# Rework of the per-head mixing stage of the second block: double-buffered product slots, reduction shared between the Vector engine and GPSIMD, and the scratch allocation around it

A Trainium2 kernel in raw Bass, reviewed for correctness before it was run.

## The reference

~~~python
import numpy as np
import jax
import jax.numpy as jnp
def _softmax(x, axis=-1):
    return jax.nn.softmax(x, axis=axis)
def _gelu(x):
    return jax.nn.gelu(x, approximate=True)
def _silu(x):
    return jax.nn.silu(x)
def _sigmoid(x):
    return jax.nn.sigmoid(x)
def _layernorm(x, axis=-1, eps=1e-05):
    m = jnp.mean(x, axis=axis, keepdims=True)
    v = jnp.var(x, axis=axis, keepdims=True)
    return (x - m) / jnp.sqrt(v + eps)
def _scatter_add(tgt, idx, src, axis=0):
    return tgt.at[idx].add(src)
def _segment_sum(src, seg, n):
    return jax.ops.segment_sum(src, seg, n)
kernel_name = 'mk_decoder_preln_d1_seqx_r4_133749'
def setup_inputs(seed: int=0):
    np.random.seed(seed)
    _w = jnp.asarray
    def _rec_inputs():
        import jax
        import jax.numpy as jnp
        _rk = jax.random.key(seed)
        x = 0.0003765 + 1 * jax.random.normal(jax.random.fold_in(_rk, 1), (8, 256, 512), jnp.float32)
        _lenS = 256 - jax.random.randint(jax.random.fold_in(_rk, 7), (8,), 0, max(1, 256 // 4) + 1, jnp.int32)
        _lenS2 = 256 - jax.random.randint(jax.random.fold_in(_rk, 8), (8,), 0, max(1, 256 // 4) + 1, jnp.int32)
        _ctx_2048P = jax.random.normal(jax.random.fold_in(_rk, 11), (8, 16, 512), jnp.float32)
        _ctx_2048c = jax.random.dirichlet(jax.random.fold_in(_rk, 511), 0.3 * jnp.ones((16,), jnp.float32), (8, 256))
        _ctx_2048t = jnp.einsum('bsk,bkd->bsd', _ctx_2048c, _ctx_2048P)
        _ctx_2048t = _ctx_2048t * jax.lax.rsqrt(jnp.mean(jnp.square(_ctx_2048t)) + 1e-12) * 0.953939
        ctx_2048 = -0.000292821 + 1.00034 * (_ctx_2048t + 0.3 * jax.random.normal(jax.random.fold_in(_rk, 611), (8, 256, 512), jnp.float32))
        return (x, ctx_2048)
    x, ctx_2048 = _rec_inputs()
    def _L0_attn_setup():
        import jax, jax.numpy as jnp
        import numpy as np
        import math
        N_HEADS = 32
        N_GROUPS = 8
        D_HEAD = 64
        D_MODEL = 512
        def _rope(x):
            S, D = (x.shape[-2], x.shape[-1])
            inv_freq = 1.0 / 10000.0 ** (jnp.arange(0, D, 2, dtype=jnp.float32) / D)
            freqs = jnp.arange(S, dtype=jnp.float32)[:, None] * inv_freq[None, :]
            cos = jnp.repeat(jnp.cos(freqs), 2, axis=-1)
            sin = jnp.repeat(jnp.sin(freqs), 2, axis=-1)
            x2 = x.reshape(*x.shape[:-1], D // 2, 2)
            rot = jnp.stack([-x2[..., 1], x2[..., 0]], axis=-1).reshape(x.shape)
            return x * cos + rot * sin
        key = jax.random.key(seed)
        ks = jax.random.split(key, 6)
        hidden_states = jax.random.normal(ks[0], (2, 512, D_MODEL), dtype=jnp.float32)
        s = 0.02
        Wq = jax.random.normal(ks[1], (D_MODEL, N_HEADS * D_HEAD), dtype=jnp.float32) * s
        Wk = jax.random.normal(ks[2], (D_MODEL, N_GROUPS * D_HEAD), dtype=jnp.float32) * s
        Wv = jax.random.normal(ks[3], (D_MODEL, N_GROUPS * D_HEAD), dtype=jnp.float32) * s
        Wo = jax.random.normal(ks[4], (N_HEADS * D_HEAD, D_MODEL), dtype=jnp.float32) * s
        bo = jnp.zeros((D_MODEL,), dtype=jnp.float32)
        return {'hidden_states': hidden_states, 'Wq': Wq, 'Wk': Wk, 'Wv': Wv, 'Wo': Wo, 'bo': bo}
    _L0_attn_all = _L0_attn_setup()
    _L0_attn_in = {k: v for k, v in _L0_attn_all.items() if k in ('Wq', 'Wk', 'Wv', 'Wo', 'bo')}
    del _L0_attn_all
    def _L0_xattn_setup():
        import jax, jax.numpy as jnp
        import numpy as np
        key = jax.random.key(seed)
        k1, k2, k3, k4, k5 = jax.random.split(key, 5)
        B, D_MODEL, L = (2, 256, 512)
        HEAD_DIM = 8
        H = D_MODEL // HEAD_DIM
        return {'k': jax.random.normal(k1, (B, D_MODEL, L), dtype=jnp.float32), 'v': jax.random.normal(k2, (B, D_MODEL, L), dtype=jnp.float32), 'q': jax.random.normal(k3, (B, D_MODEL, L), dtype=jnp.float32), 'ssm_kernel': jax.random.normal(k4, (H, L), dtype=jnp.float32), 'D': jax.random.normal(k5, (H,), dtype=jnp.float32), 'head_dim': HEAD_DIM}
    _L0_xattn_all = _L0_xattn_setup()
    _L0_xattn_in = {k: v for k, v in _L0_xattn_all.items() if k in ('ssm_kernel', 'D')}
    del _L0_xattn_all
    def _L0_ffn_setup():
        import jax, jax.numpy as jnp
        import numpy as np
        GROUP_SIZE = 64
        def ternary_quant(w_fp32, g=GROUP_SIZE):
            w = w_fp32.astype(jnp.bfloat16)
            w_g = w.reshape(-1, g)
            scale = jnp.clip(jnp.mean(jnp.abs(w_g), axis=-1, keepdims=True), 1e-08, None)
            q = jnp.clip(jnp.round(w_g / scale), -1, 1)
            w_hat = (q * scale).reshape(w.shape)
            return w + jax.lax.stop_gradient(w_hat - w)
        def rms_norm(x):
            eps = jnp.finfo(x.dtype).eps.astype(jnp.float32)
            xf = x.astype(jnp.float32)
            inv = jax.lax.rsqrt(jnp.mean(xf * xf, axis=-1, keepdims=True) + eps)
            return (xf * inv).astype(x.dtype)
        key = jax.random.key(seed)
        k1, k2, k3 = jax.random.split(key, 3)
        B, S, D = (2, 512, 512)
        H = 4 * D
        x = jax.random.normal(k1, (B, S, D), dtype=jnp.float32).astype(jnp.bfloat16)
        w_gate_up = jax.random.normal(k2, (2 * H, D), dtype=jnp.float32) * 0.02
        w_proj = jax.random.normal(k3, (D, H), dtype=jnp.float32) * 0.02
        return {'x': x, 'w_gate_up': w_gate_up, 'w_proj': w_proj}
    _L0_ffn_all = _L0_ffn_setup()
    _L0_ffn_in = {k: v for k, v in _L0_ffn_all.items() if k in ('w_gate_up', 'w_proj')}
    del _L0_ffn_all
    return {'x': x, 'ctx_2048': ctx_2048, 'L0_attn_Wq': _L0_attn_in['Wq'], 'L0_attn_Wk': _L0_attn_in['Wk'], 'L0_attn_Wv': _L0_attn_in['Wv'], 'L0_attn_Wo': _L0_attn_in['Wo'], 'L0_attn_bo': _L0_attn_in['bo'], 'L0_xattn_ssm_kernel': _L0_xattn_in['ssm_kernel'], 'L0_xattn_D': _L0_xattn_in['D'], 'L0_ffn_w_gate_up': _L0_ffn_in['w_gate_up'], 'L0_ffn_w_proj': _L0_ffn_in['w_proj']}
def reference(x, ctx_2048, L0_attn_Wq, L0_attn_Wk, L0_attn_Wv, L0_attn_Wo, L0_attn_bo, L0_xattn_ssm_kernel, L0_xattn_D, L0_ffn_w_gate_up, L0_ffn_w_proj):
    import jax
    import jax.numpy as jnp
    def _L0_attn_ref(hidden_states, Wq, Wk, Wv, Wo, bo):
        import jax, jax.numpy as jnp
        import numpy as np
        import math
        N_HEADS = 32
        N_GROUPS = 8
        D_HEAD = 64
        D_MODEL = 512
        def _rope(x):
            S, D = (x.shape[-2], x.shape[-1])
            inv_freq = 1.0 / 10000.0 ** (jnp.arange(0, D, 2, dtype=jnp.float32) / D)
            freqs = jnp.arange(S, dtype=jnp.float32)[:, None] * inv_freq[None, :]
            cos = jnp.repeat(jnp.cos(freqs), 2, axis=-1)
            sin = jnp.repeat(jnp.sin(freqs), 2, axis=-1)
            x2 = x.reshape(*x.shape[:-1], D // 2, 2)
            rot = jnp.stack([-x2[..., 1], x2[..., 0]], axis=-1).reshape(x.shape)
            return x * cos + rot * sin
        N, S, _ = hidden_states.shape
        n_rep = N_HEADS // N_GROUPS
        q = (hidden_states @ Wq).reshape(N, S, N_HEADS, D_HEAD).transpose(0, 2, 1, 3)
        k = (hidden_states @ Wk).reshape(N, S, N_GROUPS, D_HEAD).transpose(0, 2, 1, 3)
        v = (hidden_states @ Wv).reshape(N, S, N_GROUPS, D_HEAD).transpose(0, 2, 1, 3)
        q = _rope(q)
        k = _rope(k)
        k = jnp.repeat(k, n_rep, axis=1)
        v = jnp.repeat(v, n_rep, axis=1)
        scores = jnp.einsum('bhsd,bhtd->bhst', q, k)
        slopes = 2.0 ** (-(jnp.arange(1, N_HEADS + 1, dtype=jnp.float32) * 8.0 / N_HEADS))
        pos = jnp.arange(S, dtype=jnp.float32)
        alibi = -jnp.abs(pos[:, None] - pos[None, :])[None] * slopes[:, None, None]
        scores = (scores + alibi[None]) / math.sqrt(D_HEAD)
        scores = 30.0 * jnp.tanh(scores / 30.0)
        causal = jnp.tril(jnp.ones((S, S), dtype=bool))
        scores = jnp.where(causal[None, None], scores, -jnp.inf)
        probs = jax.nn.softmax(scores, axis=-1)
        ctx = jnp.einsum('bhst,bhtd->bhsd', probs, v)
        ctx = ctx.transpose(0, 2, 1, 3).reshape(N, S, N_HEADS * D_HEAD)
        return ctx @ Wo + bo
    def _L0_xattn_ref(k, v, q, ssm_kernel, D, head_dim):
        import jax, jax.numpy as jnp
        import numpy as np
        B, HD, L = k.shape
        H = HD // head_dim
        fft_size = 2 * L
        k_ = k.reshape(B, H, head_dim, L)
        v_ = v.reshape(B, H, head_dim, L)
        q_ = q.reshape(B, H, head_dim, L)
        kv = jnp.einsum('bhil,bhjl->bijhl', k_, v_)
        kv_f = jnp.fft.rfft(kv, n=fft_size)
        kernel_f = jnp.fft.rfft(ssm_kernel, n=fft_size)
        y = jnp.fft.irfft(kv_f * kernel_f, n=fft_size)[..., :L]
        out = y + kv * D[None, None, None, :, None]
        out = jnp.einsum('bijhl,bhil->bjhl', out, q_)
        out = jnp.transpose(out, (0, 2, 1, 3)).reshape(B, H * head_dim, L)
        return out.astype(k.dtype)
    def _L0_ffn_ref(x, w_gate_up, w_proj):
        import jax, jax.numpy as jnp
        import numpy as np
        GROUP_SIZE = 64
        def ternary_quant(w_fp32, g=GROUP_SIZE):
            w = w_fp32.astype(jnp.bfloat16)
            w_g = w.reshape(-1, g)
            scale = jnp.clip(jnp.mean(jnp.abs(w_g), axis=-1, keepdims=True), 1e-08, None)
            q = jnp.clip(jnp.round(w_g / scale), -1, 1)
            w_hat = (q * scale).reshape(w.shape)
            return w + jax.lax.stop_gradient(w_hat - w)
        def rms_norm(x):
            eps = jnp.finfo(x.dtype).eps.astype(jnp.float32)
            xf = x.astype(jnp.float32)
            inv = jax.lax.rsqrt(jnp.mean(xf * xf, axis=-1, keepdims=True) + eps)
            return (xf * inv).astype(x.dtype)
        wq_gu = ternary_quant(w_gate_up)
        gu = jnp.einsum('bsd,hd->bsh', x, wq_gu)
        gate, up = jnp.split(gu, 2, axis=-1)
        h = jax.nn.silu(gate) * up
        hn = rms_norm(h)
        wq_p = ternary_quant(w_proj)
        return jnp.einsum('bsh,dh->bsd', hn, wq_p)
    x = x + _L0_attn_ref(_layernorm(x, axis=-1), L0_attn_Wq, L0_attn_Wk, L0_attn_Wv, L0_attn_Wo, L0_attn_bo)
    x = x + _L0_xattn_ref(ctx_2048, ctx_2048, _layernorm(x, axis=-1), L0_xattn_ssm_kernel, L0_xattn_D, 8)
    x = x + _L0_ffn_ref(_layernorm(x, axis=-1), L0_ffn_w_gate_up, L0_ffn_w_proj)
    return x
_drawn_inputs = setup_inputs
def setup_inputs(seed=0):
    import zlib
    import numpy as np
    out = dict(_drawn_inputs(seed))
    spreads = {'L0_attn_bo': (0.0, 0.1)}
    factors = {'L0_attn_Wq': 4.55, 'L0_attn_Wk': 4.544, 'L0_ffn_w_gate_up': 5.229, 'L0_ffn_w_proj': 5.222}
    for name, (base, spread) in spreads.items():
        noise = np.random.default_rng([zlib.crc32(name.encode()), seed]).standard_normal(out[name].shape)
        drawn = base * np.exp(spread * noise) if base else spread * noise
        out[name] = jnp.asarray(drawn.astype(out[name].dtype))
    for name, factor in factors.items():
        out[name] = (out[name] * factor).astype(out[name].dtype)
    return out
~~~

## The kernel before

This version passed the check below.

Parts that the change does not touch are left out, as marked.

~~~python
from contextlib import ExitStack
import concourse.bass as bass
import numpy as np
from concourse import mybir
F32 = mybir.dt.float32
F16 = mybir.dt.float16
BF16 = mybir.dt.bfloat16
I32 = mybir.dt.int32
ALU = mybir.AluOpType
ACT = mybir.ActivationFunctionType
AX_X = mybir.AxisListType.X
AX_XY = mybir.AxisListType.XY
ABSMAX = bass.bass_isa.ReduceOp.absmax
P = 128
B, S, D = 8, 256, 512
TT = S // P
DB = D // P
NH, NG, DH = 32, 8, 64
REP = NH // NG
QT, KT = NH // 2, NG // 2
KV = NG * DH
CB = NH * DH // P
CAUSAL = S + P
HM, HD = 32, 8
ND = HD // 2
NP = HD * ND + HD // 2
WRAP = HD + ND - 1
LB = D // P
HID = 4 * D
HB = HID // P
GROUP = 64
AHEAD = 4
WQT = (2 * HID * D + D * HID) // (P * 512) // B
GUT = 2 * HID // P // B
LN_EPS = 1e-5
RMS_EPS = float(np.finfo(np.float32).eps)
ACT_SCALE = 2.0 ** 8
W_TOP = 2.0 ** 13
QK_DOWN = 2.0 ** -16
V_DOWN = 2.0 ** -17
SQ = 32
Q_PIECES, O_PIECES = 4, 8
RING = 3
CAP = 30.0
SLOPES = [float(np.float32(2.0) ** np.float32(-(h + 1) * 8.0 / NH)) for h in range(NH)]
def decoder_layer(nc, x, ctx_pairs, wq, wk, wv, wo, bo, kern, dcoef, w_gu, w_p, rope_cos, rope_sin, dist, ident, out):
    x2_d = nc.dram_tensor("x2_scratch", (B * S, D), F32).ap()
    kpad_d = nc.dram_tensor("kernel_padded", (HM, P + D), F32).ap()
    guq_d = nc.dram_tensor("gate_up_ternary", (2 * HID, D), BF16).ap()
    pq_d = nc.dram_tensor("proj_ternary", (D, HID), BF16).ap()
# ... lines 51 to 57 left out
    with ExitStack() as stack:
        def sem(name):
            return stack.enter_context(nc.semaphore(name))
        def sb_in(where):
            return lambda name, shape, dt=F32: where.enter_context(nc.sbuf_tensor(name, shape, dt))
        sb = sb_in(stack)
        bank = stack.enter_context(nc.psum_tensor("bank", [P, 8, 512], F32))
# ... lines 65 to 69 left out
        exponent = sb("exponent", [P, 1])
        with ExitStack() as p1:
            sb1 = sb_in(p1)
            w_hi = sb1("w_hi", [P, DB, NH * DH + 2 * KV], F16)
# ... lines 74 to 92 left out
            rsumT = sb1("rsumT", [P, 2 * S])
            rinv = sb1("rinv", [P, 2 * S // SQ])
            ctx32 = sb1("ctx32", [P, 2, 2, S])
            wmax = sb1("wmax", [P, 4])
            wmax_piece = sb1("wmax_piece", [P, Q_PIECES + O_PIECES])
            wtop = sb1("wtop", [P, 4])
            wpow = sb1("wpow", [P, 4])
            winv = sb1("winv", [P, 4])
            wscale = sb1("wscale", [P, 4])
            cap_scale = sb1("cap_scale", [P, 1])
            dist_scale = sb1("dist_scale", [P, 1])
            undo_o = sb1("undo_o", [P, 1])
            dcol = sb1("dcol", [HM, 1])
            gsum = sb1("gsum", [P, WQT, 512 // GROUP])
            gscale = sb1("gscale", [P, WQT, 512 // GROUP], BF16)
            gthr = sb1("gthr", [P, WQT, 512 // GROUP])
            w_bf = sb1("w_bf", [P, WQT, 512], BF16)
            wffn = sb1("wffn", [P, WQT, 512])
        with ExitStack() as p2:
            sb2 = sb_in(p2)
            x2r = sb2("x2r", [P, B * TT, D])
            hbuf = sb2("hbuf", [P, 2 * TT, D])
            ln2_stats = sb2("ln2_stats", [P, B * TT, 6])
            ln2_mv = sb2("ln2_mv", [P, B * TT, 2])
            ln2_var = sb2("ln2_var", [P, B * TT])
            ln2_rstd = sb2("ln2_rstd", [P, B * TT])
            kv = sb2("kv", [P, 2, LB * B, NP])
            cpair = sb2("cpair", [P, AHEAD, LB * B, WRAP])
            toep = sb2("toep", [P, AHEAD, D])
            outT = sb2("outT", [P, LB, B, HM, HD])
            with ExitStack() as p2a:
                sb2a = sb_in(p2a)
                qT = sb2a("qT", [P, LB, B, HM, WRAP])
                prod = sb2a("prod", [P, LB * B, HD, HD])
                guT = sb2a("guT", [P, DB, 2 * HID], BF16)
                pT = sb2a("pT", [P, HB, D], BF16)
                sqsum = sb2a("sqsum", [P, 2, 2 * S])
                sumT = sb2a("sumT", [P, S])
                mean = sb2a("mean", [P, S // SQ])
                rms = sb2a("rms", [P, S // SQ])
                rmsT = sb2a("rmsT", [P, S])
                ones = sb2a("ones", [P, P])
            with ExitStack() as p3:
                sb3 = sb_in(p3)
                stage = hbuf[:, TT:, :].rearrange("p a d -> p (a d)").rearrange("p (l s) -> p l s", l=LB)
                h3_hi = sb3("h3_hi", [P, 2, DB, S], F16)
                h3_lo = sb3("h3_lo", [P, 2, DB, S], F16)
                silu = sb3("silu", [P, 2, 2 * S])
                hid = sb3("hid", [P, 2, HB, S])
                hn_hi = sb3("hn_hi", [P, HB, S], F16)
                square = toep[:, 0:2, :]
                hn_lo = kv[:].rearrange("p a c n -> p (a c n)").bitcast(F16)[:, 0:HB * S].rearrange("p (c s) -> p c s", c=HB)
        wq_raw = region_o[:].rearrange("p (k n) -> p k n", k=DB)
        wo_parts = region_o[:].bitcast(F16).rearrange("p (v c n) -> p v c n", v=2, c=CB)
        wo_hi, wo_lo = wo_parts[:, 0], wo_parts[:, 1]
        wk_raw = region_c[:, 0:DB * KV].rearrange("p (k n) -> p k n", k=DB)
        wv_raw = region_c[:, DB * KV:2 * DB * KV].rearrange("p (k n) -> p k n", k=DB)
        sc = region_c[:].rearrange("p (n h c) -> p n h c", n=3, h=REP)
        kpad = w_bf[0:HM].rearrange("p t n -> p (t n)").bitcast(F32)[:, 0:P + D]
        wffn_parts = wffn[:].rearrange("p t n -> p (t n)").bitcast(BF16).rearrange("p (v t n) -> p v t n", v=2, t=WQT)
        wo_raw = wffn[:, 0:4].rearrange("p (v c) n -> p v c n", v=2)
        w_by, w_ternary = wffn_parts[:, 0], wffn_parts[:, 1]
        I_K, I_V, I_Q, I_O = range(4)
        q_cols = [slice(c * (NH * DH // Q_PIECES), (c + 1) * (NH * DH // Q_PIECES)) for c in range(Q_PIECES)]
        o_rows = [slice(c * (CB // O_PIECES), (c + 1) * (CB // O_PIECES)) for c in range(O_PIECES)]
        k_cols, v_cols = slice(NH * DH, NH * DH + KV), slice(NH * DH + KV, NH * DH + 2 * KV)
        W_PIECES = {
            I_K: [(wk_raw, w_hi[:, :, k_cols], w_lo[:, :, k_cols])],
            I_V: [(wv_raw, w_hi[:, :, v_cols], w_lo[:, :, v_cols])],
            I_Q: [(wq_raw[:, :, c], w_hi[:, :, c], w_lo[:, :, c]) for c in q_cols],
            I_O: [(wo_raw[:, c % 2], wo_hi[:, rows, :], wo_lo[:, rows, :]) for c, rows in enumerate(o_rows)],
        }
        FIRST = {I_K: 0, I_V: 1, I_Q: 2, I_O: 2 + Q_PIECES}
        consts_in = sem("consts_in")
        ident_in = sem("ident_in")
        rope_in = sem("rope_in")
        kern_in = sem("kern_in")
        w_in = [sem(f"w_in{n}") for n in range(2 + Q_PIECES)]
# ... lines 171 to 211 left out
        masked = sem("masked")
        pv_filled = sem("pv_filled")
        sums_copied = sem("sums_copied")
        rsum_turned = sem("rsum_turned")
        rsum_inverted = sem("rsum_inverted")
        rsum_done = sem("rsum_done")
        ctx_hi_done = sem("ctx_hi_done")
        ctx_lo_done = sem("ctx_lo_done")
        pv_free = sem("pv_free")
        wo_filled = sem("wo_filled")
        wo_undone = sem("wo_undone")
        x2_ready = sem("x2_ready")
        x2_stored = sem("x2_stored")
        w_rounded = sem("w_rounded")
        quant_step = sem("quant_step")
        spread_done = sem("spread_done")
        quant_stored = sem("quant_stored")
        x2r_in = sem("x2r_in")
        tern_in = sem("tern_in")
        qT_free = sem("qT_free")
        h2_done = sem("h2_done")
        t2_filled = sem("t2_filled")
        qT_done = sem("qT_done")
        toep_in = [sem(f"toep_in{p}") for p in range(AHEAD)]
        kv_ready = sem("kv_ready")
        y_filled = sem("y_filled")
        y_free = sem("y_free")
        mix_done = sem("mix_done")
        ones_done = sem("ones_done")
        staged = sem("staged")
        to_filled = sem("to_filled")
        x3_done = sem("x3_done")
        h3_done = sem("h3_done")
        t3_filled = sem("t3_filled")
        h3_hi_done = sem("h3_hi_done")
        h3_lo_done = sem("h3_lo_done")
        up_filled = sem("up_filled")
        silu_done = sem("silu_done")
        hid_done = sem("hid_done")
        square_done = sem("square_done")
        sqsum_done = sem("sqsum_done")
        sum_filled = sem("sum_filled")
        sum_turned = sem("sum_turned")
        rms_turned = sem("rms_turned")
        mean_done = sem("mean_done")
        rms_done = sem("rms_done")
        hn_done = sem("hn_done")
        hn_hi_done = sem("hn_hi_done")
        hn_lo_done = sem("hn_lo_done")
        down_filled = sem("down_filled")
        y_done = sem("y_done")
        out_stored = sem("out_stored")
        N_ROPE, N_CONST = 2, 2
        QUANT_STORES = 16 * (1 + WQT - GUT)
        STEPS = NG + 2
        PREP_AT, TURN_AT = 0, 1
        WO_SCALED = O_PIECES // 2
        OUT_AT, TURN3_AT = 1, 4
        PLACED_K, PLACED_Q = 16 * 8, 16 * 4
        QUANT_STEPS = 11
        THRESHOLDS, DIGITS = 4, 8
        TURN = 512
        GU_TURNS = 2 * HID // TURN
        TURNS = GU_TURNS + HID // TURN
        K_BANK = 4
# ... lines 277 to 284 left out
        def _(sp):
# ... lines 286 to 321 left out
            def place(dst, src, v, done):
                for rows in (0, P // 2):
                    to, at = rows + (1 - v) * DH // 2, rows + v * DH // 2
                    sp.dma_start(dst[to:to + DH // 2], src[at:at + DH // 2]).then_inc(done, 16)
            def place_parts(b):
                sp.wait_ge(k_lo_done, 2 * (b + 1))
# ... lines 328 to 353 left out
            def load_head(h, p):
                src = bass.AP(kpad_d.tensor, h * (P + D) + 1, [[1, P], [1, D]])
                sp.dma_start(toep[:, p, :], src).then_inc(toep_in[p], 16)
                sp.dma_start(cpair[:, p], ctx_pairs[h]).then_inc(toep_in[p], 16)
            def turn_over(b):
# ... lines 359 to 363 left out
                load_ffn(b)
            with sp.Fori(1, B - 2) as b:
                turn_over(b)
                sp.wait_ge(t_filled, TT * (b + 2))
# ... lines 368 to 380 left out
            store_ffn(B - 1)
            sp.wait_ge(y_filled, 1)
            for h in range(2, AHEAD):
                load_head(h, h)
            with sp.Fori(0, HM // AHEAD - 1) as n:
                for p in range(AHEAD):
                    sp.wait_ge(y_filled, AHEAD * n + p + 1)
                    load_head(AHEAD * n + p + AHEAD, p)
            with sp.Fori(0, B) as b:
                sp.wait_ge(y_done, TT * (b + 1))
                sp.dma_start(out_t[b], x2r[:, bass.ds(TT * b, TT), :]).then_inc(out_stored, 16)
            sp.wait_ge(out_stored, 16 * B)
        @block.tensor
        def _(pe):
            def split_product(dst, pairs, first, last):
                n = len(pairs)
                for k, ((lh, ll), (rh, rl)) in enumerate(pairs):
                    pe.matmul(dst, lh, rh, start=first and k == 0, stop=False)
                    pe.matmul(dst, lh, rl, start=False, stop=False)
# ... lines 400 to 515 left out
            def convolve(h, n):
                p = n % 2
                pe.wait_ge(kv_ready, h + 1)
                for l in range(LB):
                    dst = bank[:, 4 * p + l, :].rearrange("p (b c) -> p b c", c=HD * HD)[:, :, 0:NP]
                    for m in range(l + 1):
                        d = l - m
                        mm = pe.matmul(dst, toep[:, n, d * P:(d + 1) * P], kv[:, p, m * B:(m + 1) * B, :],
                                       start=(m == 0), stop=(m == l))
                mm.then_inc(y_filled, 1)
            convolve(0, 0)
            with pe.Fori(0, B // 2) as b:
# ... lines 528 to 534 left out
            for h in range(2, AHEAD):
                pe.wait_ge(y_free, h - 1)
                convolve(h, h)
            with pe.Fori(1, HM // AHEAD) as q:
                for n in range(AHEAD):
                    pe.wait_ge(y_free, AHEAD * q + n - 1)
                    convolve(AHEAD * q + n, n)
            def turn_out(b):
# ... lines 543 to 608 left out
        def _(act):
# ... lines 610 to 653 left out
            def spread(f, what, step):
                act.wait_ge(quant_step, QUANT_STEPS * f + step)
                act.copy(w_by.rearrange("p t (n c) -> p t n c", c=GROUP),
                         what[:].unsqueeze(3).to_broadcast([P, WQT, 512 // GROUP, GROUP])).then_inc(spread_done, 1)
            def attend(b, first=False, last=False):
                for step in range(STEPS):
# ... lines 660 to 713 left out
            with act.Fori(0, B // 2) as pair:
                for i in range(2 * TT):
# ... lines 716 to 719 left out
                    act.copy(dst[:, :, :, 0:HD], src)
                    act.copy(dst[:, :, :, HD:WRAP], src[:, :, :, 0:WRAP - HD]).then_inc(qT_free, 1)
            act.wait_ge(quant_stored, QUANT_STORES * B)
            for n in range(TURNS):
                act.wait_ge(y_filled, n * (HM // TURNS) + 2)
                if n:
                    act.wait_ge(tern_in, 16 * n)
# ... lines 727 to 732 left out
            def stage_out(b):
                act.copy(stage.rearrange("p l (h r) -> p l h r", r=HD),
                         outT[:, :, bass.ds(b, 1), :, :].rearrange("p l a h r -> p l (a h) r")).then_inc(staged, 1)
            def high3(b, p):
                for i in range(TT):
# ... lines 738 to 749 left out
            def ffn(b, p, first=False, last=False):
# ... lines 751 to 762 left out
                square_of(b, p, HB // 2 - 1, first)
            act.wait_ge(mix_done, HM + 1)
            stage_out(0)
            high3(0, 0)
# ... lines 767 to 776 left out
        def _(dve):
# ... lines 778 to 781 left out
            def standardise(dst, src, i, n, done):
                dve.wait_ge(rstd_done, n + 1)
                dve.tensor_scalar(dst, src, ln_mv[:, i, 0:1], ln_rstd[:, i:i + 1], ALU.subtract, ALU.mult).then_inc(done, 1)
            def prepare(b):
                dve.wait_ge(xin_in, 16 * (b + 1))
# ... lines 787 to 796 left out
            def rotate(n, u, cos, sin, parts_done):
# ... lines 798 to 802 left out
                dve.tensor_tensor(parts[lower, n, 1], src[upper], table(sin, upper), ALU.mult)
                dve.tensor_tensor(parts[upper, n, 1], src[lower], table(sin, lower), ALU.mult).then_inc(parts_done, 1)
            def rotate_keys(b, first=False):
                if not first:
# ... lines 807 to 810 left out
            def sum_keys(b):
                for u in range(2):
                    dve.wait_ge(k_parts, 2 * b + u + 1)
                    dve.tensor_tensor(parts[:, u, 0], parts[:, u, 0], parts[:, u, 1], ALU.add).then_inc(k_summed, 1)
            def low_keys(b, u):
                dve.wait_ge(k_hi_done, 2 * b + u + 1)
# ... lines 817 to 828 left out
            def bias(b, g):
                for h in range(REP):
                    dve.wait_ge(sc_filled, REP * (NG * b + g) + h + 1)
                    last = dve.scalar_tensor_tensor(sc[:, g % 3, h, :], dist_s[:], SLOPES[REP * g + h],
                                                    bank[:, 2 + h, 0:CAUSAL], ALU.mult, ALU.add)
                last.then_inc(biased, 1)
            def normalise(b, g, first):
# ... lines 836 to 839 left out
                dve.wait_ge(rsum_turned, n)
                dve.reciprocal(rinv[:], rsumT[:].rearrange("p (n c) -> p n c", c=SQ)[:, :, 0]).then_inc(rsum_inverted, 1)
                dve.wait_ge(rsum_inverted, n)
                dve.transpose(rsumT[:], rinv[:].unsqueeze(2).to_broadcast([P, 2 * S // SQ, SQ])).then_inc(rsum_done, 1)
                dve.wait_ge(rsum_done, n)
                if g >= 2:
# ... lines 846 to 848 left out
                for o in range(2):
                    rows = slice(o * DH, (o + 1) * DH)
                    last = dve.tensor_tensor(ctx32[rows, g % 2].rearrange("p h s -> p (h s)"), bank[0:DH, pv_bank(g) + o, :],
                                             rsumT[rows], ALU.mult)
                last.then_inc(pv_free, 1)
            def output(b, i, dst=None):
# ... lines 855 to 857 left out
                scratch = ctx32[:].rearrange("p a h s -> p (a h s)")[:, i * D:(i + 1) * D]
                dve.scalar_tensor_tensor(scratch, bank[:, 6 + i, :], undo_o[:], bo_s[:], ALU.mult, ALU.add).then_inc(wo_undone, 1)
                dve.wait_ge(wo_undone, TT * b + i + 1)
                dve.tensor_tensor(xres[:, i, :] if dst is None else dst, xres[:, i, :], scratch, ALU.add).then_inc(x2_ready, 1)
                if i == TT - 1:
                    dve.sem_inc(pv_free, 1)
# ... lines 864 to 874 left out
            def largest_of_pieces(n):
                first, end = FIRST[n] - 2, FIRST[n] - 2 + len(W_PIECES[n])
                dve.wait_ge(wpiece_done, end)
                dve.tensor_reduce(wmax[:, n:n + 1], wmax_piece[:, first:end], AX_X, ALU.max).then_inc(wmax_done, 1)
            def find_scale(n):
                dve.wait_ge(wtop_done, n + 1)
# ... lines 881 to 887 left out
                dve.wait_ge(wscale_step, 4 * n + 3)
                dve.tensor_scalar(wscale[:, one], winv[:, one], W_TOP, None, ALU.mult).then_inc(wscale_step, 1)
            def low_weight(n, c):
                raw, hi, lo = W_PIECES[n][c]
                dve.wait_ge(w_hi_done, FIRST[n] + c + 1)
                dve.scalar_tensor_tensor(lo, raw, wscale[:, n:n + 1], hi, ALU.mult, ALU.subtract).then_inc(w_lo_done, 1)
            def weigh_wo(step):
                if step < WO_SCALED:
# ... lines 896 to 899 left out
                if step == WO_SCALED:
                    find_scale(I_O)
                    dve.tensor_scalar(undo_o[:], wpow[:, I_V:I_V + 1], wpow[:, I_O:I_O + 1],
                                      1.0 / (ACT_SCALE * W_TOP * W_TOP * V_DOWN), ALU.mult, ALU.mult).then_inc(undo_done, 1)
            def statistics2(n):
                step = 2 * B * TT + 2 * n
# ... lines 906 to 908 left out
            def find_thresholds(f):
                base = QUANT_STEPS * f
                dve.wait_ge(w_rounded, f + 1)
                dve.tensor_reduce(gsum[:], w_bf[:].rearrange("p t (n c) -> p t n c", c=GROUP), AX_X, ALU.add,
                                  apply_absolute_value=True).then_inc(quant_step, 1)
                dve.wait_ge(quant_step, base + 1)
                dve.tensor_scalar(gscale[:], gsum[:], 1.0 / GROUP, 1e-8, ALU.mult, ALU.max).then_inc(quant_step, 1)
                dve.wait_ge(quant_step, base + 2)
                dve.tensor_scalar(gthr[:], gscale[:], 257.0 / 512.0, None, ALU.mult).then_inc(quant_step, 1)
                dve.wait_ge(quant_step, base + 3)
                cut = gthr[:].bitcast(I32)
                dve.tensor_scalar(cut, cut, -0x10000, None, ALU.bitwise_and).then_inc(quant_step, 1)
            def find_digits(f):
# ... lines 922 to 924 left out
                dve.wait_ge(quant_step, base + THRESHOLDS + 1)
                dve.tensor_tensor(w_by, w_bf[:], w_by, ALU.add).then_inc(quant_step, 1)
                dve.wait_ge(quant_step, base + THRESHOLDS + 2)
                dve.tensor_scalar(w_by, w_by, 0.0, None, ALU.is_lt).then_inc(quant_step, 1)
                dve.wait_ge(quant_step, base + THRESHOLDS + 3)
                dve.tensor_tensor(w_ternary, w_ternary, w_by, ALU.subtract).then_inc(quant_step, 1)
            def scale_digits(f):
                base = QUANT_STEPS * f
                dve.wait_ge(spread_done, 2 * f + 2)
                dve.tensor_tensor(w_ternary, w_ternary, w_by, ALU.mult).then_inc(quant_step, 1)
                dve.wait_ge(quant_step, base + DIGITS + 1)
                dve.tensor_tensor(w_by, w_ternary, w_bf[:], ALU.subtract).then_inc(quant_step, 1)
                dve.wait_ge(quant_step, base + DIGITS + 2)
                dve.tensor_tensor(w_ternary, w_bf[:], w_by, ALU.add).then_inc(quant_step, 1)
            def attend(b, first=False, last=False):
                for step in range(STEPS):
# ... lines 941 to 996 left out
            dve.tensor_scalar(cap_scale[:], wpow[:, I_K:I_K + 1], wpow[:, I_Q:I_Q + 1], by / (DH ** 0.5 * CAP),
                              ALU.mult, ALU.mult)
            dve.tensor_scalar(dist_scale[:], winv[:, I_K:I_K + 1], winv[:, I_Q:I_Q + 1], 1.0 / by, ALU.mult, ALU.mult
                              ).then_inc(undo_done, 1)
            dve.memset(kpad[:, 0:P], 0.0).then_inc(kpad_step, 1)
# ... lines 1002 to 1012 left out
            dve.wait_ge(kern_in, 32)
            dve.tensor_tensor(kpad[:, P:P + 1], kpad[:, P:P + 1], dcol[:], ALU.add).then_inc(kpad_step, 1)
            dve.wait_ge(consts_in, 16 * N_CONST)
            dve.wait_ge(undo_done, 1)
            dve.tensor_scalar(dist_s[:], dist_s[:], dist_scale[:], None, ALU.mult).then_inc(undo_done, 1)
            dve.wait_ge(undo_done, 2)
            dve.wait_ge(w_lo_done, FIRST[I_Q])
            dve.sem_inc(pv_free, 1)
            attend(0, first=True)
            with dve.Fori(1, B - 1) as b:
                attend(b)
            attend(B - 1, last=True)
            find_thresholds(B - 1)
            find_digits(B - 1)
            scale_digits(B - 1)
            for i in range(TT):
                output(B - 1, i, x2r[:, (B - 1) * TT + i, :])
            for i in range(TT):
                dve.wait_ge(x2_ready, TT * (B - 1) + i + 1)
                statistics2((B - 1) * TT + i)
            for n in range(B * TT):
                if n == 0:
                    dve.wait_ge(rstd_done, B + 1)
                if n == (B - 1) * TT:
                    dve.wait_ge(rstd_done, B + 2)
                if n >= 2 * TT:
                    dve.wait_ge(qT_free, n - 2 * TT + 1)
                dve.tensor_scalar(hbuf[:, n % (2 * TT), :], x2r[:, n, :], ln2_mv[:, n, 0:1], ln2_rstd[:, n:n + 1],
                                  ALU.subtract, ALU.mult).then_inc(h2_done, 1)
            dve.wait_ge(qT_free, TT * B)
            dve.sem_inc(mix_done, 1)
            with dve.Fori(0, HM // 2) as hp:
                for p in range(2):
                    h = 2 * hp + p
                    dve.wait_ge(y_filled, h + 1)
                    pairs = bank[:, 4 * p:4 * p + 4, :].rearrange("p l (b x) -> p (l b) x", b=B)
                    y = pairs[:, :, 0:ND * HD].rearrange("p c (n r) -> p c n r", r=HD)
                    opposite = pairs[:, :, ND * HD:NP]
                    q = qT[:, :, :, bass.ds(h, 1), :].rearrange("p l b a r -> p (l b) (a r)")
                    q_ahead = bass.AP(q.tensor, q.offset, [q.ap[0], [HM * WRAP, LB * B], [1, ND], [1, HD]])
                    dve.wait_ge(mix_done, h + 1)
                    dve.tensor_tensor(prod[:, :, :, 0:ND].rearrange("p c r n -> p c n r"), y, q_ahead, ALU.mult)
                    for n in range(1, ND):
                        for lo_r, hi_r, to in ((0, HD - n, n), (HD - n, HD, 0)):
                            dve.tensor_tensor(prod[:, :, to:to + hi_r - lo_r, ND - 1 + n], y[:, :, n, lo_r:hi_r],
                                              q[:, :, lo_r:hi_r], ALU.mult)
                    for to, of in ((0, ND), (ND, 0)):
                        last = dve.tensor_tensor(prod[:, :, to:to + ND, HD - 1], opposite, q[:, :, of:of + ND], ALU.mult)
                    last.then_inc(y_free, 1)
                    dve.wait_ge(y_free, h + 1)
                    dve.tensor_reduce(outT[:, :, :, bass.ds(h, 1), :].rearrange("p l b a r -> p (l b) (a r)"), prod[:], AX_X,
                                      ALU.add).then_inc(mix_done, 1)
            def residual(b):
                for i in range(TT):
                    tok = x2r[:, bass.ds(TT * b + i, 1), :].rearrange("p a d -> p (a d)")
                    dve.wait_ge(to_filled, TT * b + i + 1)
                    dve.tensor_tensor(tok, bank[:, 6 + i, :], tok, ALU.add).then_inc(x3_done, 1)
                    wait_apart(dve, x3_done, TT * b + i + 1)
                    statistics(tok, i, 2 * B * TT + TT * b + i)
            def residual_standardised(b):
                for i in range(TT):
                    tok = x2r[:, bass.ds(TT * b + i, 1), :].rearrange("p a d -> p (a d)")
                    standardise(hbuf[:, i, :], tok, i, B + 2 + b, h3_done)
            def low3(b, p):
                for i in range(TT):
                    dve.wait_ge(h3_hi_done, TT * b + i + 1)
                    dve.scalar_tensor_tensor(h3_lo[:, p, :, i * P:(i + 1) * P], bank[:, 6 + i, :].rearrange("p (k s) -> p k s", k=DB),
                                             ACT_SCALE, h3_hi[:, p, :, i * P:(i + 1) * P], ALU.mult, ALU.subtract
                                             ).then_inc(h3_lo_done, 1)
            def gated(b, p, n):
                dve.wait_ge(silu_done, HB // 2 * b + n + 1)
                dve.scalar_tensor_tensor(hid[:, p, 2 * n:2 * n + 2, :].rearrange("p a s -> p (a s)"), bank[:, 2 + n % 2, :],
                                         1.0 / ACT_SCALE, silu[:, n % 2], ALU.mult, ALU.mult).then_inc(hid_done, 1)
            def mean_square(b):
                dve.wait_ge(sum_filled, b + 1)
                dve.transpose(sumT[:], bank[:, 4, 0:S]).then_inc(sum_turned, 1)
                wait_apart(dve, sum_turned, b + 1)
                dve.tensor_scalar(mean[:], sumT[:].rearrange("p (n c) -> p n c", c=SQ)[:, :, 0], 1.0 / (HID * ACT_SCALE ** 2),
                                  RMS_EPS / ACT_SCALE ** 2, ALU.mult, ALU.add).then_inc(mean_done, 1)
            def spread_rms(b):
                wait_apart(dve, rms_done, b + 1)
                dve.transpose(rmsT[:], rms[:].unsqueeze(2).to_broadcast([P, S // SQ, SQ])).then_inc(rms_turned, 1)
            def scaled(b, p, q):
                if q == 0:
                    dve.wait_ge(rms_turned, b + 1)
                    dve.wait_ge(square_done, HB // 2 * (b + 1))
                h = hid[:, p, 4 * q:4 * q + 4, :]
                dve.tensor_tensor(h, h, rmsT[:].unsqueeze(1).to_broadcast([P, 4, S]), ALU.mult).then_inc(hn_done, 1)
            def low_hidden(b, p, q):
                dve.wait_ge(hn_hi_done, 4 * b + q + 1)
                rows = slice(4 * q, 4 * q + 4)
                dve.tensor_tensor(hn_lo[:, rows, :], hid[:, p, rows, :], hn_hi[:, rows, :], ALU.subtract).then_inc(hn_lo_done, 1)
            def finish(b):
                for i in range(TT):
                    tok = x2r[:, bass.ds(TT * b + i, 1), :].rearrange("p a d -> p (a d)")
                    dve.wait_ge(down_filled, TT * b + i + 1)
                    dve.scalar_tensor_tensor(tok, bank[:, 4 + i, :], 1.0 / ACT_SCALE, tok, ALU.mult, ALU.add).then_inc(y_done, 1)
            def ffn(b, p, first=False, last=False):
                for n in range(HB // 2):
# ... lines 1112 to 1126 left out
                if not first:
                    finish(b - 1)
            dve.wait_ge(mix_done, HM + 1)
            dve.memset(ones[:], 1.0).then_inc(ones_done, 1)
            residual(0)
            residual_standardised(0)
            low3(0, 0)
            ffn(0, 0, first=True)
            ffn(1, 1)
            with dve.Fori(1, B // 2 - 1) as i:
                ffn(2 * i, 0)
                ffn(2 * i + 1, 1)
# ... lines 1139 to 1147 left out
        def _(pool):
            def deviation(n, steps=None, mv=ln_mv, var=ln_var, rstd=ln_rstd, tiles=slice(0, TT)):
                wait_apart(pool, ln_step, 2 * TT * (n + 1) if steps is None else steps)
                v, r = var[:, tiles], rstd[:, tiles]
                pool.tensor_scalar(v, mv[:, tiles, 1], LN_EPS, None, ALU.add).then_inc(var_done, 1)
                pool.wait_ge(var_done, n + 1)
                pool.tensor_tensor(r, v, exponent[:].to_broadcast([P, tiles.stop - tiles.start]), ALU.pow).then_inc(rstd_done, 1)
            def deviation3(b):
                deviation(B + 2 + b, 2 * TT * (2 * B + b + 1))
            def add_parts(b, u):
                n = (u + 2) % RING
                pool.wait_ge(q_parts, NG * b + u + 1)
                pool.tensor_tensor(parts[:, n, 0], parts[:, n, 0], parts[:, n, 1], ALU.add).then_inc(q_summed, 1)
            def low_queries(b, u, first=False):
                pool.wait_ge(q_hi_done, NG * b + u + 1)
# ... lines 1163 to 1202 left out
                        low_queries(b + 1, u - 1)
                    if u <= 2:
                        low_ctx(b, NG - 3 + u)
                if not last:
                    low_queries(b + 1, NG - 1)
            pool.memset(exponent[:], -0.5).then_inc(fills, 1)
            pool.memset(v1[:, :, :, DH:P], 1.0).then_inc(fills, 1)
            pool.wait_ge(fills, 1)
            deviation(0)
            for n in (I_K, I_V, I_Q):
                largest(n)
            for u in range(NG):
                add_parts(0, u)
                if u:
                    low_queries(0, u - 1, first=True)
            low_queries(0, NG - 1)
            attend(0, first=True)
            with pool.Fori(1, B - 1) as b:
                attend(b)
            attend(B - 1, last=True)
            def products(n):
                p = n % 2
                c = cpair[:, n]
                ahead = bass.AP(c.tensor, c.offset, [c.ap[0], [WRAP, LB * B], [1, ND], [1, HD]])
                here = c[:, :, 0:HD].unsqueeze(2).to_broadcast([P, LB * B, ND, HD])
                pool.tensor_tensor(kv[:, p, :, 0:ND * HD].rearrange("p c (n r) -> p c n r", r=HD), here, ahead, ALU.mult)
                pool.tensor_tensor(kv[:, p, :, ND * HD:NP], c[:, :, 0:ND], c[:, :, ND:HD], ALU.mult).then_inc(kv_ready, 1)
            early, rest = slice(0, (B - 1) * TT), slice((B - 1) * TT, B * TT)
            deviation(B, 2 * (B * TT + early.stop), ln2_mv, ln2_var, ln2_rstd, early)
            pool.wait_ge(toep_in[0], 32)
            products(0)
            deviation(B + 1, 2 * (B * TT + rest.stop), ln2_mv, ln2_var, ln2_rstd, rest)
            pool.wait_ge(toep_in[1], 32)
            products(1)
            for n in range(2, AHEAD):
                pool.wait_ge(toep_in[n], 32)
                pool.wait_ge(y_filled, n - 1)
                products(n)
            with pool.Fori(1, HM // AHEAD) as q:
                for n in range(AHEAD):
                    pool.wait_ge(toep_in[n], 32 * (q + 1))
                    pool.wait_ge(y_filled, AHEAD * q + n - 1)
                    products(n)
            def accumulate(b, p, n):
                wait_apart(pool, square_done, HB // 2 * b + n + 1)
                if n == 0:
                    pool.tensor_copy(sqsum[:, p], square[:, 0]).then_inc(sqsum_done, 1)
                else:
                    pool.wait_ge(sqsum_done, HB // 2 * b + n)
                    pool.tensor_tensor(sqsum[:, p], sqsum[:, p], square[:, n % 2], ALU.add).then_inc(sqsum_done, 1)
            def inverse_rms(b):
                pool.wait_ge(mean_done, b + 1)
                pool.tensor_tensor(rms[:], mean[:], exponent[:].to_broadcast([P, S // SQ]), ALU.pow).then_inc(rms_done, 1)
            def ffn(b, p, first=False, last=False):
                for n in range(HB // 2):
                    accumulate(b, p, n)
                    if n == 0 and not first:
                        inverse_rms(b - 1)
                    if n == 2 and not last:
                        deviation3(b + 1)
            deviation3(0)
            ffn(0, 0, first=True)
            ffn(1, 1)
            with pool.Fori(1, B // 2 - 1) as i:
                ffn(2 * i, 0)
                ffn(2 * i + 1, 1)
            ffn(B - 2, 0)
            ffn(B - 1, 1, last=True)
            inverse_rms(B - 1)
def shape_constants():
    inv_freq = (1.0 / np.float32(10000.0) ** (np.arange(0, DH, 2, dtype=np.float32) / np.float32(DH))).astype(np.float32)
    freqs = inv_freq[:, None] * np.arange(S, dtype=np.float32)[None, :]
    cos = np.tile(np.cos(freqs).astype(np.float32), (4, 1)) * np.float32(QK_DOWN)
    sin = np.tile(np.sin(freqs).astype(np.float32), (4, 1)) * np.float32(QK_DOWN)
# ... lines 1277 to 1280 left out
def kernel(x, ctx_2048, L0_attn_Wq, L0_attn_Wk, L0_attn_Wv, L0_attn_Wo, L0_attn_bo, L0_xattn_ssm_kernel, L0_xattn_D,
           L0_ffn_w_gate_up, L0_ffn_w_proj):
    import concourse.bacc as bacc
    from concourse.bass_utils import run_bass_kernel_spmd
    def by_tiles(w, heads):
        w = np.asarray(w)
        return w.reshape(D, KT, 2, heads, DH // 2, 2).transpose(0, 1, 3, 5, 2, 4).reshape(D, -1)
    c = np.asarray(ctx_2048).reshape(B, HM, HD, LB, P).transpose(1, 4, 3, 0, 2)[:, ::-1]
    c = np.concatenate([c, c[..., 0:WRAP - HD]], axis=-1).reshape(HM, P, LB * B, WRAP)
    cos, sin, dist, ident = shape_constants()
    arrays = {
# ... lines 1292 to 1297 left out
    aps = [nc.dram_tensor(n, a.shape, mybir.dt.from_np(a.dtype), kind="ExternalInput").ap() for n, a in arrays.items()]
    out = nc.dram_tensor("out", (B, S, D), F32, kind="ExternalOutput").ap()
# ... lines 1300 to 1303 left out
~~~

## The change

The Vector engine multiplies each head's 36 convolved pair products by the query into 64 slots, laid out so that slot index modulo 8 is the output row. Four multiplies then replace the many short strided ones. The sum over eight terms becomes a tree: GPSIMD folds 64 slots to 32 (`halve`), and the Vector engine folds 32 to 16 to 8 (`gather`) one head later. `prod` gets two buffers so that GPSIMD works on one head while the Vector engine multiplies the next. The FFN scratch moves into the later allocation scope to pay for the second buffer.

~~~diff
--- before.py
+++ after.py
@@ -122,25 +122,25 @@
             outT = sb2("outT", [P, LB, B, HM, HD])
             with ExitStack() as p2a:
                 sb2a = sb_in(p2a)
                 qT = sb2a("qT", [P, LB, B, HM, WRAP])
-                prod = sb2a("prod", [P, LB * B, HD, HD])
+                prod = sb2a("prod", [P, 2, LB * B, HD * HD])
                 guT = sb2a("guT", [P, DB, 2 * HID], BF16)
                 pT = sb2a("pT", [P, HB, D], BF16)
-                sqsum = sb2a("sqsum", [P, 2, 2 * S])
-                sumT = sb2a("sumT", [P, S])
-                mean = sb2a("mean", [P, S // SQ])
-                rms = sb2a("rms", [P, S // SQ])
-                rmsT = sb2a("rmsT", [P, S])
-                ones = sb2a("ones", [P, P])
             with ExitStack() as p3:
                 sb3 = sb_in(p3)
                 stage = hbuf[:, TT:, :].rearrange("p a d -> p (a d)").rearrange("p (l s) -> p l s", l=LB)
                 h3_hi = sb3("h3_hi", [P, 2, DB, S], F16)
                 h3_lo = sb3("h3_lo", [P, 2, DB, S], F16)
                 silu = sb3("silu", [P, 2, 2 * S])
                 hid = sb3("hid", [P, 2, HB, S])
                 hn_hi = sb3("hn_hi", [P, HB, S], F16)
+                sqsum = sb3("sqsum", [P, 2, 2 * S])
+                sumT = sb3("sumT", [P, S])
+                mean = sb3("mean", [P, S // SQ])
+                rms = sb3("rms", [P, S // SQ])
+                rmsT = sb3("rmsT", [P, S])
+                ones = sb3("ones", [P, P])
                 square = toep[:, 0:2, :]
                 hn_lo = kv[:].rearrange("p a c n -> p (a c n)").bitcast(F16)[:, 0:HB * S].rearrange("p (c s) -> p c s", c=HB)
         wq_raw = region_o[:].rearrange("p (k n) -> p k n", k=DB)
         wo_parts = region_o[:].bitcast(F16).rearrange("p (v c n) -> p v c n", v=2, c=CB)
@@ -235,8 +235,10 @@
         toep_in = [sem(f"toep_in{p}") for p in range(AHEAD)]
         kv_ready = sem("kv_ready")
         y_filled = sem("y_filled")
         y_free = sem("y_free")
+        halved = sem("halved")
+        quartered = sem("quartered")
         mix_done = sem("mix_done")
         ones_done = sem("ones_done")
         staged = sem("staged")
         to_filled = sem("to_filled")
@@ -1040,29 +1042,40 @@
                 dve.tensor_scalar(hbuf[:, n % (2 * TT), :], x2r[:, n, :], ln2_mv[:, n, 0:1], ln2_rstd[:, n:n + 1],
                                   ALU.subtract, ALU.mult).then_inc(h2_done, 1)
             dve.wait_ge(qT_free, TT * B)
             dve.sem_inc(mix_done, 1)
-            with dve.Fori(0, HM // 2) as hp:
+            def mix(h, p):
+                pairs = bank[:, 4 * p:4 * p + 4, :].rearrange("p l (b x) -> p (l b) x", b=B)
+                y = pairs[:, :, 0:ND * HD].rearrange("p c (n r) -> p c n r", r=HD)
+                opposite = pairs[:, :, ND * HD:NP]
+                q = qT[:, :, :, bass.ds(h, 1), :].rearrange("p l b a r -> p (l b) (a r)")
+                q_ahead = bass.AP(q.tensor, q.offset, [q.ap[0], [HM * WRAP, LB * B], [1, ND], [1, HD]])
+                q_same = q[:, :, 0:HD].unsqueeze(2).to_broadcast([P, LB * B, ND - 1, HD])
+                slots = prod[:, p]
+                behind = slots[:, :, ND * HD:]
+                shifted = bass.AP(behind.tensor, behind.offset + 1, [behind.ap[0], [HD * HD, LB * B], [HD + 1, ND - 1], [1, HD]])
+                left = bass.AP(behind.tensor, behind.offset, [behind.ap[0], [HD * HD, LB * B], [HD + 1, ND]])
+                dve.wait_ge(y_filled, h + 1)
+                dve.tensor_tensor(slots[:, :, 0:ND * HD].rearrange("p c (n r) -> p c n r", r=HD), y, q_ahead, ALU.mult)
+                dve.tensor_tensor(shifted, y[:, :, 1:ND, :], q_same, ALU.mult)
+                dve.tensor_tensor(left, opposite, q[:, :, ND:HD], ALU.mult)
+                dve.tensor_tensor(behind[:, :, ND * HD - ND:], opposite, q[:, :, 0:ND], ALU.mult).then_inc(y_free, 1)
+            def gather(h, p):
+                slots = prod[:, p]
+                dve.wait_ge(halved, h + 1)
+                dve.tensor_tensor(slots[:, :, 0:2 * HD], slots[:, :, 0:2 * HD], slots[:, :, 2 * HD:4 * HD], ALU.add
+                                  ).then_inc(quartered, 1)
+                dve.wait_ge(quartered, h + 1)
+                dve.tensor_tensor(outT[:, :, :, bass.ds(h, 1), :].rearrange("p l b a r -> p (l b) (a r)"), slots[:, :, 0:HD],
+                                  slots[:, :, HD:2 * HD], ALU.add).then_inc(mix_done, 1)
+            mix(0, 0)
+            mix(1, 1)
+            gather(0, 0)
+            with dve.Fori(1, HM // 2) as hp:
                 for p in range(2):
-                    h = 2 * hp + p
-                    dve.wait_ge(y_filled, h + 1)
-                    pairs = bank[:, 4 * p:4 * p + 4, :].rearrange("p l (b x) -> p (l b) x", b=B)
-                    y = pairs[:, :, 0:ND * HD].rearrange("p c (n r) -> p c n r", r=HD)
-                    opposite = pairs[:, :, ND * HD:NP]
-                    q = qT[:, :, :, bass.ds(h, 1), :].rearrange("p l b a r -> p (l b) (a r)")
-                    q_ahead = bass.AP(q.tensor, q.offset, [q.ap[0], [HM * WRAP, LB * B], [1, ND], [1, HD]])
-                    dve.wait_ge(mix_done, h + 1)
-                    dve.tensor_tensor(prod[:, :, :, 0:ND].rearrange("p c r n -> p c n r"), y, q_ahead, ALU.mult)
-                    for n in range(1, ND):
-                        for lo_r, hi_r, to in ((0, HD - n, n), (HD - n, HD, 0)):
-                            dve.tensor_tensor(prod[:, :, to:to + hi_r - lo_r, ND - 1 + n], y[:, :, n, lo_r:hi_r],
-                                              q[:, :, lo_r:hi_r], ALU.mult)
-                    for to, of in ((0, ND), (ND, 0)):
-                        last = dve.tensor_tensor(prod[:, :, to:to + ND, HD - 1], opposite, q[:, :, of:of + ND], ALU.mult)
-                    last.then_inc(y_free, 1)
-                    dve.wait_ge(y_free, h + 1)
-                    dve.tensor_reduce(outT[:, :, :, bass.ds(h, 1), :].rearrange("p l b a r -> p (l b) (a r)"), prod[:], AX_X,
-                                      ALU.add).then_inc(mix_done, 1)
+                    mix(2 * hp + p, p)
+                    gather(2 * hp + p - 1, 1 - p)
+            gather(HM - 1, 1)
             def residual(b):
                 for i in range(TT):
                     tok = x2r[:, bass.ds(TT * b + i, 1), :].rearrange("p a d -> p (a d)")
                     dve.wait_ge(to_filled, TT * b + i + 1)
@@ -1226,8 +1239,13 @@
                 ahead = bass.AP(c.tensor, c.offset, [c.ap[0], [WRAP, LB * B], [1, ND], [1, HD]])
                 here = c[:, :, 0:HD].unsqueeze(2).to_broadcast([P, LB * B, ND, HD])
                 pool.tensor_tensor(kv[:, p, :, 0:ND * HD].rearrange("p c (n r) -> p c n r", r=HD), here, ahead, ALU.mult)
                 pool.tensor_tensor(kv[:, p, :, ND * HD:NP], c[:, :, 0:ND], c[:, :, ND:HD], ALU.mult).then_inc(kv_ready, 1)
+            def halve(h, p):
+                pool.wait_ge(y_free, h + 1)
+                slots = prod[:, p]
+                pool.tensor_tensor(slots[:, :, 0:ND * HD], slots[:, :, 0:ND * HD], slots[:, :, ND * HD:], ALU.add
+                                   ).then_inc(halved, 1)
             early, rest = slice(0, (B - 1) * TT), slice((B - 1) * TT, B * TT)
             deviation(B, 2 * (B * TT + early.stop), ln2_mv, ln2_var, ln2_rstd, early)
             pool.wait_ge(toep_in[0], 32)
             products(0)
@@ -1237,13 +1255,17 @@
             for n in range(2, AHEAD):
                 pool.wait_ge(toep_in[n], 32)
                 pool.wait_ge(y_filled, n - 1)
                 products(n)
+                halve(n - 2, n % 2)
             with pool.Fori(1, HM // AHEAD) as q:
                 for n in range(AHEAD):
                     pool.wait_ge(toep_in[n], 32 * (q + 1))
                     pool.wait_ge(y_filled, AHEAD * q + n - 1)
                     products(n)
+                    halve(AHEAD * q + n - 2, n % 2)
+            for h in range(HM - 2, HM):
+                halve(h, h % 2)
             def accumulate(b, p, n):
                 wait_apart(pool, square_done, HB // 2 * b + n + 1)
                 if n == 0:
                     pool.tensor_copy(sqsum[:, p], square[:, 0]).then_inc(sqsum_done, 1)
~~~

## The check

The check is the build for the chip, then a run in the instruction-level simulator with its race detector on. The run must end, and the outputs must be finite and agree with the reference within bounds. The ways it can end:

A. it passes
B. a data race: two accesses to the same memory (SBUF, PSUM or DRAM) that nothing orders, a PSUM bank conflict among them
C. a semaphore race: a wait that different increments can meet, or an increment or clear that is not ordered with a wait and can change what the wait sees
D. deadlock or hang: instructions wait on each other for ever, whether the build finds the cycle, the simulator stops, or the run times out
E. NaN or inf turns up in an output or on the way
F. wrong values: finite, but they differ from the reference by more than the check allows
G. a read of memory that was never written or still holds another tile's data, or an access out of bounds
H. the build refuses the kernel: no space, an operand or instruction that the hardware rules do not allow, or a check of the builder such as low-precision accumulation
I. the chip stops the program with an error

## The review, before the run

**Slot layout.** The ahead products fill slots 0..31 at 8n+r, which is row r.
- In `behind`, `shifted` covers 1..8, 10..17 and 19..26. Position 1+9(n-1)+r modulo 8 is (r+n) modulo 8, the right row.
- `left` covers 0, 9, 18, 27, which are rows 0..3, with `q[:, :, ND:HD]`.
- The last slice covers 28..31, which are rows 4..7, with `q[:, :, 0:ND]`.
- All 32 positions are written exactly once, so there is no unwritten read and no overlap. Folding at 32, 16 and 8 keeps the index modulo 8.

**Shapes.** `shifted`, `y[:, :, 1:ND, :]` and `q_same` are all [128, 32, 3, 8], three free dims like the old `q_ahead` multiply. Each multiply has one PSUM input. GPSIMD touches only SBUF. Everything is fp32, and only the order of summation changes.

**Semaphore counts.**
- `y_free`: one per `mix`, 32 in all, from the Vector engine alone.
- `halved`: h = 0, 1 from the peeled trips, 4q+n-2 = 2..29 from the loop, then 30 and 31. That is 32 increments in order, and `n % 2` matches the parity of h.
- `gather`: 0, then 2hp+p-1 = 1..30, then 31. Buffer `1 - p` has the right parity.
- `mix_done`: one `sem_inc` plus 32 gives 33, the `HM + 1` that later code waits for.

**Deadlock.** GPSIMD runs `products(h)` before `halve(h-2)`.
- `mix(h)` needs `convolve(h)`, hence `products(h)`, which stands behind `halve(h-3)` and so needs only `mix(h-3)`.
- `gather(h-1)` needs `halve(h-1)`, behind `products(h+1)`. That needs `y_filled` at h and a load issued once `y_filled` reaches h-2. Both are available.
- The tail has no more products and runs `halve(30)` and `halve(31)`. No cycle appears.

**PSUM.** `mix` still raises `y_free` on its last bank read. The convolution two heads later waits for it.

**Cross-engine use of `prod`.** `halve(h)` waits `y_free` at h+1, after all four multiplies. `gather` waits `halved`. `mix(h)` follows `gather(h-2)`, which already waited for `halve(h-2)`. GPSIMD on one buffer and the Vector engine on the other are disjoint.

**Same-engine use of `prod`: least trust.**
- Inside `gather`, the read after write is guarded by `dve.wait_ge(quartered, h + 1)`.
- The second add of `gather(h-2)` reads slots 0..15 of `prod[:, p]`. The very next engine instruction, the first multiply of `mix(h)`, writes slots 0..31 of the same buffer.
- The old `dve.wait_ge(mix_done, h + 1)`, which covered this, is gone. `y_filled` does not imply that `gather(h-2)` finished.
- What remains is program order on one in-order engine, for a write after a read. The Trainium skill, "VectorE: DVE Perf Modes", reports measured staleness for same-engine read-after-write, not for this direction. The later instruction consumes its inputs after the earlier one has consumed its own. A detector that demands a semaphore for every same-engine conflict would still report it.

**Space.**
- `p2` holds 97,408 B per partition. `p2a` is 45,056 + 16,384 + 32,768 + 16,384 = 110,592 B. The total is 208,000 B.
- The Trainium skill, "SBUF — State Buffer", gives about 208 KiB usable (212,992 B). The margin is about 4,800 B for `exponent` and the few hidden persistent tensors, which look small.

**Overlays.**
- `p3` now needs 53,248 + 6,720 = 59,968 B and lies over `qT` plus `prod`, 61,440 B. It stops short of `guT`, which must survive.
- `ones`, `sqsum`, `sumT` and `rmsT` lie over `prod[:, 1]`. Their first writes follow `mix_done` at 33, directly or through ACT.
- `guT` and `pT` shift by 8 KiB. Their loads still wait for `quant_stored` and `y_filled` at 2.
- The new half of `prod` covers mid-`p1` memory, whose last readers precede the convolutions. `w_bf` and `wffn` are allocated at the end of `p1`, so they should lie above it. Part of `p1` is not shown.

Chances: A 54, B 33, C 2, D 2, E 1, F 2, G 2, H 4, I 0.

Forecast: A.

## The result

The version failed with a data race.

~~~text
RaceCondition: Single-core race (core 0)
WRITE(prod) without proper synchronization with prior op READ(prod) which is DVE instruction #1150, but this WRITE is only synchronized with DVE instructions through #1149.
Prior Instruction I-7006 : DVE TensorTensor wait:S[quartered]>=1 out=[dt.float32@outT_set:[[8192, 128], [256, 32], [1, 8]]] in=[dt.float32@prod_set:[[4096, 128], [64, 32], [1, 8]], dt.float32@prod_set+8:[[4096, 128], [64, 32], [1, 8]]] op=AluOpType.add  update:S[mix_done]++1
Current Instruction I-7017 : DVE TensorTensor out=[dt.float32@prod_set:[[4096, 128], [64, 32], [1, 32]]] in=[dt.float32@bank_set:[[4096, 128], [64, 32], [1, 32]], dt.float32@qT_set:R[DVE_tmp_7022][[11264, 128], [352, 32], [1, 4], [1, 8]]] op=AluOpType.mult 
~~~

## The repair

A later version passed the same check. Against the failing version:

~~~diff
--- before.py
+++ after.py
@@ -1037,44 +1037,47 @@
                     dve.wait_ge(rstd_done, B + 1)
                 if n == (B - 1) * TT:
                     dve.wait_ge(rstd_done, B + 2)
                 if n >= 2 * TT:
                     dve.wait_ge(qT_free, n - 2 * TT + 1)
                 dve.tensor_scalar(hbuf[:, n % (2 * TT), :], x2r[:, n, :], ln2_mv[:, n, 0:1], ln2_rstd[:, n:n + 1],
                                   ALU.subtract, ALU.mult).then_inc(h2_done, 1)
             dve.wait_ge(qT_free, TT * B)
             dve.sem_inc(mix_done, 1)
-            def mix(h, p):
+            def mix(h, p, first=False):
                 pairs = bank[:, 4 * p:4 * p + 4, :].rearrange("p l (b x) -> p (l b) x", b=B)
                 y = pairs[:, :, 0:ND * HD].rearrange("p c (n r) -> p c n r", r=HD)
                 opposite = pairs[:, :, ND * HD:NP]
                 q = qT[:, :, :, bass.ds(h, 1), :].rearrange("p l b a r -> p (l b) (a r)")
                 q_ahead = bass.AP(q.tensor, q.offset, [q.ap[0], [HM * WRAP, LB * B], [1, ND], [1, HD]])
                 q_same = q[:, :, 0:HD].unsqueeze(2).to_broadcast([P, LB * B, ND - 1, HD])
                 slots = prod[:, p]
                 behind = slots[:, :, ND * HD:]
                 shifted = bass.AP(behind.tensor, behind.offset + 1, [behind.ap[0], [HD * HD, LB * B], [HD + 1, ND - 1], [1, HD]])
                 left = bass.AP(behind.tensor, behind.offset, [behind.ap[0], [HD * HD, LB * B], [HD + 1, ND]])
                 dve.wait_ge(y_filled, h + 1)
-                dve.tensor_tensor(slots[:, :, 0:ND * HD].rearrange("p c (n r) -> p c n r", r=HD), y, q_ahead, ALU.mult)
                 dve.tensor_tensor(shifted, y[:, :, 1:ND, :], q_same, ALU.mult)
                 dve.tensor_tensor(left, opposite, q[:, :, ND:HD], ALU.mult)
-                dve.tensor_tensor(behind[:, :, ND * HD - ND:], opposite, q[:, :, 0:ND], ALU.mult).then_inc(y_free, 1)
+                dve.tensor_tensor(behind[:, :, ND * HD - ND:], opposite, q[:, :, 0:ND], ALU.mult)
+                if not first:
+                    dve.wait_ge(mix_done, h)
+                dve.tensor_tensor(slots[:, :, 0:ND * HD].rearrange("p c (n r) -> p c n r", r=HD), y, q_ahead, ALU.mult
+                                  ).then_inc(y_free, 1)
             def gather(h, p):
                 slots = prod[:, p]
                 dve.wait_ge(halved, h + 1)
                 dve.tensor_tensor(slots[:, :, 0:2 * HD], slots[:, :, 0:2 * HD], slots[:, :, 2 * HD:4 * HD], ALU.add
                                   ).then_inc(quartered, 1)
                 dve.wait_ge(quartered, h + 1)
                 dve.tensor_tensor(outT[:, :, :, bass.ds(h, 1), :].rearrange("p l b a r -> p (l b) (a r)"), slots[:, :, 0:HD],
                                   slots[:, :, HD:2 * HD], ALU.add).then_inc(mix_done, 1)
-            mix(0, 0)
-            mix(1, 1)
+            mix(0, 0, first=True)
+            mix(1, 1, first=True)
             gather(0, 0)
             with dve.Fori(1, HM // 2) as hp:
                 for p in range(2):
                     mix(2 * hp + p, p)
                     gather(2 * hp + p - 1, 1 - p)
             gather(HM - 1, 1)
             def residual(b):
                 for i in range(TT):
                     tok = x2r[:, bass.ds(TT * b + i, 1), :].rearrange("p a d -> p (a d)")
~~~

## Which parts matter

Each of these was run through the same check:

- only the part of the repair at lines 1046 to 1046 (from `def mix(h, p):`) of the failing version: failed with a data race, as before
- the repair without its part at lines 1058 to 1061 (from `dve.tensor_tensor(slots[:, :, 0:ND * HD].rearrange("p c (n r) -> p c n`) of the failing version: failed with a data race, as before
- the repair without its part at lines 1070 to 1071 (from `mix(0, 0)`) of the failing version: passed the check

## Why

**The fault.** Two lines touch the same half of `prod` from the Vector engine, and nothing but queue position separates them:

- the second add of `gather`, which reads `slots[:, :, 0:HD]` and `slots[:, :, HD:2 * HD]` (slots 0..15) and raises `mix_done`;
- the first multiply of `mix`, `dve.tensor_tensor(slots[:, :, 0:ND * HD].rearrange("p c (n r) -> p c n r", r=HD), y, q_ahead, ALU.mult)`, which writes slots 0..31.

The code order is `mix(0, 0)`, `mix(1, 1)`, `gather(0, 0)`, then `mix(2, 0)` as the first work of the loop at `hp` = 1, `p` = 0. Each `mix(h)` with h ≥ 2 therefore directly follows `gather(h-2)` on the same buffer.

**The tool's message.** The prior instruction waits for `S[quartered]>=1`, writes `outT` and reads `prod_set` at offsets 0 and 8. That is the second add of `gather(0, 0)`. The current instruction writes 32 slots from `prod_set` offset 0, buffer 0, with a register-held `qT` address. That is the first multiply of `mix(2, 0)`.

"Synchronized … through #1149" fits `dve.wait_ge(quartered, h + 1)`, which proves only that the first add has finished. No wait on the second add, #1150, stands before the write.

The one wait at the head of `mix` does not help. `y_filled` at h+1 comes from `convolve(h)`, which waits for `y_free` at h-1, the end of `mix(h-2)`. `products(h)` on GPSIMD runs before `halve(h-2)`. Neither chain passes through `gather(h-2)`.

The version before had `dve.wait_ge(mix_done, h + 1)` ahead of its first write to `prod`. The change removed it when it doubled the buffer. Two buffers reduce the count needed from h+1 to h, but still need a wait.

**The repair.** It puts `dve.wait_ge(mix_done, h)` in front of the multiply into slots 0..31 and moves that multiply to the end of `mix`. One `sem_inc` plus `gather(0)` to `gather(h-2)` make 1 + (h-1) = h increments. The wait is therefore met exactly when the second add of `gather(h-2)` has completed. This is a real ordering, not a way round the checker.

The other three multiplies may run before the wait. They write slots 32..63, whose only reader is `halve(h-2)`, and `gather(h-2)` has already waited for that through `halved`.

**What the runs show.**
- The new signature alone failed as before.
- The repair without its body part (the reordering and the wait together) failed as before, so that part is needed.
- The repair without `first=True` at the calls passed. `mix(0)` then waits for 0 and `mix(1)` for 1, and the earlier `sem_inc` gives both, so the flag does nothing for this fault.

The SBUF re-allocation, the slot layout and `halve` are unchanged by the repair and have no part in the failure.

**Not settled.** The reordering and the wait were not run apart. By the code, the smallest repair is `dve.wait_ge(mix_done, h)` before the first multiply in its old place (not run). Reordering alone adds no semaphore and should still be reported (not run).

## On a chip

Nothing shown establishes harm on a chip. The Trainium skill's page "VectorE: DVE Perf Modes" measures stale data for a same-engine read after a write without a semaphore, but gives no measurement for one instruction's write after an earlier instruction's read, which is the direction here. If the later write did overtake the earlier read, head h-2 of `outT` would take in products of head h.

## The review in hindsight

The review named the cause and chose another letter. It found the exact pair of instructions, wrote "The old `dve.wait_ge(mix_done, h + 1)`, which covered this, is gone", and stated that `y_filled` does not replace it.

The sentence "What remains is program order on one in-order engine, for a write after a read" is true. The step that went wrong came after it: the forecast took program order to be enough for the check, on an argument about when the datapath consumes its inputs. The review did add that a detector wanting a semaphore "would still report it", and gave B 33, but did not settle which kind of detector this is. The check runs with a race detector on, so the question was what that detector counts as an order.

The version before held a strong hint. In the lines shown there, `mix_done` was raised only by the Vector engine, through `dve.sem_inc(mix_done, 1)` and the `tensor_reduce`. In that loop the Vector engine waited for its own counter before its first write to `prod`. No multiply in that loop reads `outT`, so the only hazard that wait could close was this write after the reduce's read of `prod`. A passing kernel that spends a self-wait on just this hazard is evidence, though not proof, that the check wants one.

The remaining counts, parities and the absence of a cycle are consistent with the repaired version passing with them unchanged.

## What to carry to other kernels

When a change adds a second buffer, keep the reuse wait and lower its count; do not drop it unless another wait or an explicit drain already orders the reuse, because trip h still overwrites what trip h-2 read. This race detector reported a write after a read on one engine, here the Vector engine, with no semaphore to order them, even though the two instructions were neighbours in one queue. When a change deletes an engine's wait on its own counter, find the hazard it closed and name the line that closes it now.
